# A change to a kernel

A Trainium2 kernel in raw Bass. Each change is traced through the code before it is run; then its result is given, and at the end why.

## The inputs

The reference program's inputs, by name, type and shape:

~~~text
x: float32 [4, 512, 256]
ctx_2048: float32 [4, 1024, 512]
mask_S_fk1: float32 [512]
mask_S_fk0: float32 [512]
L0_xattn_Wq: float32 [256, 1024]
L0_xattn_Wk: float32 [512, 1024]
L0_xattn_Wv: float32 [512, 1024]
L0_xattn_Wo: float32 [1024, 256]
L0_xattn_bo: float32 [256]
L0_xattn_token_indices_A: int32 [2]
L0_xattn_token_indices_B: int32 [2]
L1_xattn_wq: float32 [256, 256]
L1_xattn_wk: float32 [512, 64]
L1_xattn_wv: float32 [512, 64]
L1_xattn_wo: float32 [256, 256]
L1_xattn_norm_w: float32 [256]
L2_xattn_Wq: float32 [256, 1024]
L2_xattn_Wk: float32 [512, 1024]
L2_xattn_Wv: float32 [512, 1024]
L2_xattn_Wo: float32 [1024, 256]
L2_xattn_bo: float32 [256]
L2_xattn_token_indices_A: int32 [2]
L2_xattn_token_indices_B: int32 [2]
L3_xattn_Wq: float32 [256, 1024]
L3_xattn_Wk: float32 [512, 1024]
L3_xattn_Wv: float32 [512, 1024]
L3_xattn_Wo: float32 [1024, 256]
L3_xattn_bo: float32 [256]
L3_xattn_token_indices_A: int32 [2]
L3_xattn_token_indices_B: int32 [2]
~~~

## The kernel

This version passes the check below. Parts that the changes do not touch are left out, as marked.

~~~python
from contextlib import ExitStack
import concourse.bass as bass
from concourse import mybir
ALU = mybir.AluOpType
ACT = mybir.ActivationFunctionType
F32 = mybir.dt.float32
F16 = mybir.dt.float16
I32 = mybir.dt.int32
AX_X = mybir.AxisListType.X
P = 128
B, TQ, C = 4, 512, 256
TK, CT = 1024, 512
CQ, CK, KT, QT = C // P, CT // P, TK // P, TQ // P
LAYERS, PAIRS, HD, GD = 4, 8, 64, 16
STARTS = (0, PAIRS * B, (PAIRS + 4) * B, (2 * PAIRS + 4) * B)
N = (3 * PAIRS + 4) * B
# ... lines 17 to 22 left out
RING = 6
# ... lines 24 to 37 left out
ADDS = KT - 1
# ... lines 39 to 52 left out
def units(p):
    return KT * wides(p) + 2 * KT * groups(p)
# ... lines 55 to 58 left out
def has_values(p):
    return not G0 + B <= p < G1
# ... lines 61 to 72 left out
def late_queries(s):
    return s in (G0 - 2, G0 - 1)
# ... lines 75 to 77 left out
def block_bias(s, i):
    first = STARTS[3] - 2
# ... lines 80 to 113 left out
def added(kt):
    return max(kt, 1)
def bank_users():
    users = []
    def then(kind, p, bank=None):
        users.append((kind, p, (1 - users[-1][2] if users else 0) if bank is None else bank))
    for s in range(-2, N):
        now, nxt, far, past = 0 <= s < N, 0 <= s + 1 < N, 0 <= s + 2 < N, 0 <= s - 1 < N
# ... lines 122 to 127 left out
        if turned(s):
# ... lines 129 to 133 left out
            if far and not a:
                then("k0", s + 2, 1)
# ... lines 136 to 140 left out
            if far:
                then("q0", s + 2, 1 - a)
                if a:
                    then("k0", s + 2, 1)
                then("k1", s + 2, 0)
            if nxt:
                then("v0", s + 1, 1)
# ... lines 148 to 152 left out
            if nxt:
# ... lines 154 to 158 left out
        if not grouped(s):
            if s == -1:
                then("bias", 2)
                then("bias", 3)
            if rms_batch(s) is not None:
                then("ms", rms_batch(s), 0)
                then("pvb", s - 1, 1)
                then("k0", s + 2, 1)
# ... lines 167 to 188 stand in the diff
                then("pva", s)
            if past:
                then("out1", s - 1)
            if nxt and has_values(s + 1):
                then("v1", s + 1)
            if nxt and not grouped(s + 1):
                then("nm0", s + 1)
            if late_queries(s):
                then("q0", s + 2)
                then("q1", s + 2)
            if s == -2:
                then("bias", 0)
                then("bias", 1)
            continue
        if s == G0:
            then("pvb", s - 1, 0)
            then("k0", s + 2, 1)
            then("ms", rms_batch(s), 0)
            then("sum", s - 1, 0)
            then("v0", s + 1, 1)
# ... lines 209 to 211 left out
            then("k1", s + 2, 1)
# ... lines 213 to 215 left out
            then("q0", s + 2, 1)
# ... lines 217 to 223 left out
        if has_values(s + 2):
            then("k0", s + 2, 1)
            then("sum", s - 1, 0)
            then("k1", s + 2, 1)
# ... lines 228 to 250 left out
def build(nc, a, out):
    with ExitStack() as ctx:
        def sb(name, shape, dt):
            return ctx.enter_context(nc.sbuf_tensor(name, shape, dt))
        def sem(name):
            return ctx.enter_context(nc.semaphore(name))
        x32 = sb("x32", [P, CQ, B * TQ], F32)
        xh = sb("xh", [P, CQ, B * TQ], F16)
# ... lines 259 to 275 left out
        pt = sb("pt", [P, RING, 2 * TQ], F32)
        acc = sb("acc", [P, 2, 2 * TQ], F32)
# ... lines 278 to 293 left out
        ones = sb("ones_sb", [P, P], F32)
# ... lines 295 to 316 left out
        ps_sm = ctx.enter_context(nc.psum_tensor("ps_sm", [P, 2, HALF], F32))
# ... lines 318 to 320 left out
        s_x_in = [sem(f"s_x_in{b}") for b in range(B)]
        s_ctx_in = [sem(f"s_ctx_in{i}") for i in range(STAGES)]
        s_ctx_h = sem("s_ctx_h")
        s_ctx_l = [sem(f"s_ctx_l{b}") for b in range(B)]
# ... lines 325 to 331 left out
        s_init = sem("s_init")
        s_ext_k = sem("s_ext_k")
# ... lines 334 to 336 left out
        s_xs_h = sem("s_xs_h")
# ... lines 338 to 356 left out
        s_exp = sem("s_exp")
# ... lines 358 to 364 left out
        s_sum = sem("s_sum")
# ... lines 366 to 383 left out
        s_g_o = sem("s_g_o")
        s_ones = sem("s_ones")
        s_wv_in = sem("s_wv_in")
        s_wv_h = sem("s_wv_h")
# ... lines 388 to 393 stand in the diff
        s_end_rinv = sem("s_end_rinv")
        s_end_o = sem("s_end_o")
        s_end_o_h = sem("s_end_o_h")
        s_end_o_l0 = sem("s_end_o_l0")
        s_end_o_l1 = sem("s_end_o_l1")
        end_pv, end_sum = ps_sm[:, 0], ps_sm[:, 1]
# ... lines 400 to 404 left out
        def values_of(p):
            b = batch_of(p)
            if grouped(p) and b >= 2:
                return acc[:, b - 2, :].rearrange("p (k d) -> p k d", d=P)
# ... lines 409 to 412 left out
        def bias_in(n):
            return bank("bias", n) if n < 16 else ps_sm[:, 1]
# ... lines 415 to 429 left out
        def of_batch(t, b):
            return t[:, :, b * TQ:(b + 1) * TQ]
        block = ctx.enter_context(nc.Block())
        @block.sync
        def _(sp):
            def load_ctx(n):
                b, half = n // 2, n % 2
                if n >= STAGES:
                    sp.wait_ge(s_ctx_l[(n - STAGES) // 2], n % 2 + 1)
# ... lines 439 to 477 left out
            def load_x(b):
                sp.dma_start(of_batch(x32, b), of_batch(a["x_t"].rearrange("(c p) t -> p c t", p=P), b)
                             ).then_inc(s_x_in[b], 16)
# ... lines 481 to 511 left out
            for b in range(B - 1):
                sp.wait_ge(s_x, 2 * (N - B + b) + 2)
                sp.dma_start(of_batch(x_out, b), of_batch(x32, b)).then_inc(s_done, 16)
            for c in range(CQ):
                sp.wait_ge(s_x, 2 * (N - 1) + c + 1)
                sp.dma_start(of_batch(x_out, B - 1)[:, c], of_batch(x32, B - 1)[:, c]).then_inc(s_done, 16)
            sp.wait_ge(s_done, 16 * (B - 1 + CQ))
        @block.gpsimd
        def _(pool):
            G = nc.gpsimd
            def split_x_hi(layer, b):
                if layer == 0:
                    pool.wait_ge(s_x_in[b], 16)
                else:
                    done = STARTS[layer] - B + b
                    pool.wait_ge(s_x, 2 * done + 2)
                    pool.wait_ge(s_q, queries(done + 1))
                G.tensor_scalar(of_batch(xh, b), of_batch(x32, b), 1.0, None, ALU.mult).then_inc(s_xs_h, 1)
            def split_x_lo(layer, b):
                pool.wait_ge(s_xs_h, B * WIDE.index(layer) + b + 1)
                G.tensor_tensor(of_batch(xl, b), of_batch(x32, b), of_batch(xh, b), ALU.subtract).then_inc(s_xs, 1)
# ... lines 533 to 541 left out
            def context_lo(n):
                pool.wait_ge(s_ctx_h, n + 1)
                keys = slice(n % 2 * HALF, (n % 2 + 1) * HALF)
                G.tensor_tensor(ctx_l[:, n // 2, :, keys], stage[n % STAGES], ctx_h[:, n // 2, :, keys],
                                ALU.subtract).then_inc(s_ctx_l[n // 2], 1)
            def normed_lo(b):
                pool.wait_ge(s_xn_h, b + 1)
                pool.wait_ge(s_q, queries(G0 - B + b + 1))
                G.tensor_tensor(of_batch(xl, b), sq[:], of_batch(xh, b), ALU.subtract).then_inc(s_xs, 1)
            def add(p, kt):
                n = units(p) + kt
                total = acc[:, p % 2, :]
                pool.wait_ge(s_exp, n + 1)
                if kt == 1:
                    if p == 1:
                        pool.wait_ge(s_ctx_l[3], 2)
                    reaches(pool, s_sum, p - 1)
                    if G1 <= p < G1 + 2:
                        pool.wait_ge(s_pv, KT * (groups(p) + p - G1 - 1))
                    first = pt[:, (n - 1) % RING, :]
                else:
                    pool.wait_ge(s_acc, ADDS * wides(p) + kt - 1)
                    first = total
                G.tensor_tensor(total, first, pt[:, n % RING, :], ALU.add).then_inc(s_acc, 1)
            def sums_lo(p):
                pool.wait_ge(s_acc_h, splits(p) + 1)
                G.tensor_tensor(acc_l, acc[:, p % 2, :], acc_h, ALU.subtract).then_inc(s_acc_l, 1)
            def column_of_ones(p, half):
                pool.wait_ge(s_v_sb, values_before(p) + 1 + half)
                v = values_of(p)[:, half * 4:half * 4 + 4, :].rearrange("p k (g c) -> p k g c", c=GV)
                G.memset(v[:, :, :, GD:GD + 1], 1.0).then_inc(s_ones, 1)
            def normalize(p):
# ... lines 574 to 582 left out
                G.tensor_tensor(o, o, rinv[:], ALU.mult).then_inc(s_o, 1)
            def output_lo(p):
                pool.wait_ge(s_o_h, p + 1)
                reaches(pool, s_out, 2 * p)
                G.tensor_tensor(o_l[:], o_un[:, p % 2, :], o_h[:], ALU.subtract).then_inc(s_o_l, 1)
# ... lines 588 to 593 stand in the diff
                pool.wait_ge(s_end_o_h, 1)
                G.tensor_tensor(o_l[:, first], o_un[:, (N - 1) % 2, first], o_h[:, first], ALU.subtract
                                ).then_inc(s_end_o_l0, 1)
            for s in range(-2, N - 1):
# ... lines 598 to 609 stand in the diff
                splitting = s >= 0 and far and layer_of(s + 2) != GROUPED and s + 2 - STARTS[layer_of(s + 2)] < B
                if splitting:
                    split_x_hi(layer_of(s + 2), batch_of(s + 2))
                if past and split_sums(s - 1):
                    sums_lo(s - 1)
                if splitting:
                    split_x_lo(layer_of(s + 2), batch_of(s + 2))
                if summing:
                    add(s, 1)
                    add(s, 2)
                if turned(s):
                    add(s, 3)
# ... lines 622 to 626 left out
                if summing and not turned(s):
                    add(s, 3)
                if summing:
                    add(s, 4)
                if rms_batch(s) is not None and s <= G0:
                    normed_lo(rms_batch(s))
                if summing:
                    add(s, 5)
                    if s - STARTS[layer_of(s)] < B:
                        add_bo(layer_of(s), batch_of(s))
                    add(s, 6)
                    add(s, 7)
                if grouped(s + 1) and has_values(s + 1):
# ... lines 640 to 643 left out
        def _(pe):
            MM = nc.tensor.matmul
# ... lines 646 to 691 left out
            def project_k(p, half, part=None):
                b, r, w = batch_of(p), set_of(p) % 2, GK0 if grouped(p) else WK0
                keys = slice(half * HALF, (half + 1) * HALF)
                if part != 1:
                    pe.wait_ge(s_w_l, set_of(p) + 1)
                    pe.wait_ge(s_ctx_l[b], half + 1)
                    take(f"k{half}", p)
                chunks = range(CK) if part is None else range(2 * part, 2 * part + 2)
                done = products(
                    bank(f"k{half}", p),
                    [(w_h[:, r, w + c * P:w + (c + 1) * P], w_l[:, r, w + c * P:w + (c + 1) * P],
                      ctx_h[:, b, c, keys], ctx_l[:, b, c, keys]) for c in chunks], part != 1, part != 0)
                if part != 0:
                    done.then_inc(s_k, 1)
            def project_q(p, tile):
                b, r, n = batch_of(p), set_of(p) % 2, 2 * P if grouped(p) else P
                pe.wait_ge(s_w_l, set_of(p) + 1)
                pe.wait_ge(s_xs, B * layer_of(p) + b + 1)
                dst = take(f"q{tile}", p)
                cols = [slice(WQ0 + c * n + tile * P, WQ0 + c * n + (tile + 1) * P) for c in range(CQ)]
                products(dst, [(w_h[:, r, cols[c]], w_l[:, r, cols[c]], of_batch(xh, b)[:, c], of_batch(xl, b)[:, c])
                               for c in range(CQ)]).then_inc(s_q, 1)
            def project_v(p, half, tiles=range(4)):
                b = batch_of(p)
                if grouped(p):
                    pe.wait_ge(s_wv_l, 1)
                    wh, wl = wv_h, wv_l
                else:
                    wh, wl = w_h[:, set_of(p) % 2, WV0:], w_l[:, set_of(p) % 2, WV0:]
                if 0 in tiles:
                    take(f"v{half}", p)
                dst = bank(f"v{half}", p)
                for k in tiles:
                    kt = slice((half * 4 + k) * P, (half * 4 + k + 1) * P)
                    last = products(dst[:, k * P:(k + 1) * P],
                                    [(ctx_h[:, b, c, kt], ctx_l[:, b, c, kt], wh[:, c * P:(c + 1) * P],
                                      wl[:, c * P:(c + 1) * P]) for c in range(CK)])
                if 3 in tiles:
                    last.then_inc(s_v, 1)
# ... lines 731 to 736 left out
            def maxima(p, u):
# ... lines 738 to 747 left out
                if p == G0 and KT <= u < KT + 2:
                    pe.wait_ge(s_exp, units(G0))
                elif p == G1 + 1 and u == 0:
                    pe.wait_ge(s_exp, units(G1))
# ... lines 752 to 776 left out
            def scores(p, i):
# ... lines 778 to 784 left out
                for side in range(2):
                    kt = 2 * i + side
# ... lines 787 to 792 left out
                pe.wait_ge(s_ext_k, 1 + WIDE.index(layer))
                buf = 1 if layer == 2 else 0
                for j in range(4):
                    kt, rows = 2 * i + j % 2, slice(32 * j, 32 * j + 32)
# ... lines 797 to 800 left out
            def extra_scores(p, i):
                reaches(pe, s_exp, units(p) + 2 * i)
                if i == 0:
# ... lines 804 to 806 left out
                    pe.wait_ge(s_ext_k, 1 + WIDE.index(layer_of(p)))
                buf = 1 if layer_of(p) == 2 else 0
                for j in range(4):
                    kt, rows = 2 * i + j % 2, slice(32 * j, 32 * j + 32)
                    MM(ps_st[:, j % 2, j // 2, :], ext_k[rows, buf, kt * P:(kt + 1) * P], ext_q[rows, p % 2, :],
                       start=True, stop=False)
            def turned_scores(p, i):
# ... lines 814 to 817 left out
                for side in range(2):
                    kt = 2 * i + side
# ... lines 820 to 825 left out
            def group_scores(p, j):
                kt, tile, r = j // 2, j % 2, p % 3
                if p == G0 and j == 0:
                    pe.wait_ge(s_max, units(p + 1))
                else:
                    pe.wait_ge(s_exp, units(p) + j)
# ... lines 832 to 838 left out
            def group_attend(p, kt):
                pe.wait_ge(s_exp, units(p) + 2 * kt + 2)
                pe.wait_ge(s_ones, 2 * batch_of(p) + 1 + kt // 4)
# ... lines 842 to 850 left out
            def attend(p, part):
                pe.wait_ge(s_exp, units(p) + 4 * part + 4)
                pe.wait_ge(s_v_sb, values_before(p) + 1 + part)
                dst = take("pvb" if part else "pva", p)
                for k in range(4):
                    kt = part * 4 + k
# ... lines 857 to 860 left out
            def sums(p):
                if grouped(p):
# ... lines 863 to 867 left out
                    last.then_inc(s_sum, 1)
                    return
                if split_sums(p):
# ... lines 871 to 876 left out
                    last.then_inc(s_sum, 1)
                    return
                pe.wait_ge(s_acc, ADDS * (wides(p) + 1))
# ... lines 880 to 883 left out
                last.then_inc(s_sum, 1)
            def rows_of_reciprocals(p):
                pe.wait_ge(s_r_x, groups(p) + 1)
                dst = take("rb", p)
                for t in range(QT):
                    last = MM(dst[:, t * P:(t + 1) * P], rinv[:, t * P:(t + 1) * P], unit[:], start=True, stop=True)
                last.then_inc(s_rb, 1)
            def mean_squares(b):
                pe.wait_ge(s_sq, b + 1)
                dst = take("ms", b)
                for c in range(CQ):
                    last = MM(dst, ones[:], sq[:, c, :], start=c == 0, stop=c == CQ - 1)
                last.then_inc(s_ms, 1)
            def bias_matrix(n):
                w, (t, half) = n // 8, piece(n % 8)
                pe.wait_ge(s_ext_k, w + 1)
                buf = 1 if WIDE[w] == 2 else 0
                if n < 16:
                    take("bias", n)
                MM(bias_in(n), bias_q[0:32, t * P:(t + 1) * P], ext_k[0:32, buf, half * HALF:(half + 1) * HALF],
                   start=True, stop=True).then_inc(s_bias, 1)
            def wide_slot(s):
                now, nxt, far, past = 0 <= s < N, 0 <= s + 1 < N, 0 <= s + 2 < N, 0 <= s - 1 < N
# ... lines 907 to 910 left out
                def score_block(i):
                    peak()
                    if s == -1 and i < 3:
                        bias_matrix(2 * i + 2)
                    if now:
                        scores(s, i)
                    peak()
                    if s == -1 and i < 3:
                        bias_matrix(2 * i + 3)
                score_block(0)
                if rms_batch(s) is not None:
                    mean_squares(rms_batch(s))
                if past and not grouped(s - 1):
# ... lines 924 to 943 stand in the diff
                    attend(s, 0)
                if past:
                    project_out(s - 1, 1)
                score_block(3)
                if nxt and not grouped(s + 1):
                    project_v(s + 1, 1, range(0, 2))
                    rows_of_maxima(s + 1, 0)
                    project_v(s + 1, 1, range(2, 4))
                elif nxt and has_values(s + 1):
                    project_v(s + 1, 1)
                if late_queries(s):
                    project_q(s + 2, 0)
                    project_q(s + 2, 1)
                if s == -2:
                    pe.wait_ge(s_const, 16 * N_CONST)
                    pe.wait_ge(s_init, 1)
                    bias_matrix(0)
                    bias_matrix(1)
            def turned_slot(s):
                nxt, far, past = s + 1 < N, s + 2 < N, 0 <= s - 1
                places = iter(passes(s))
                def score_block(i):
                    extra_scores(s, i)
                    opening, n = next(places), block_bias(s, i)
                    if n is not None:
                        p, u = opening[0]
                        pe.wait_ge(s_max, units(p) + u)
                        bias_matrix(n)
                    for p, u in opening:
                        maxima(p, u)
                    turned_scores(s, i)
                    if n is not None:
                        pe.wait_ge(s_bias_sb, n + 1)
                    for p, u in next(places):
                        maxima(p, u)
                score_block(0)
                if far and splits_x(s):
                    project_k(s + 2, 0)
# ... lines 982 to 1024 left out
            def group_slot(s):
                first, last = s == G0, s == G1 - 1
                if first:
                    first_group_slot()
                for i in range(20 if last else 16):
# ... lines 1030 to 1063 left out
                    keyed = has_values(s + 2)
                    if i in (4, 5) and keyed:
                        project_k(s + 2, 0, i - 4)
                    if i == 7:
                        sums(s - 1)
                    if i in (7, 8) and keyed:
                        project_k(s + 2, 1, i - 7)
# ... lines 1071 to 1074 left out
                    if i == 10 + keyed:
                        if has_values(s + 1) and not last:
                            project_v(s + 1, 0)
                        if early_bias(s) is not None:
                            bias_matrix(early_bias(s))
                    if i == 11 + keyed:
                        project_q(s + 2, 0)
                    if i == 12 + keyed and has_values(s + 1) and not last:
                        project_v(s + 1, 1)
                    if i == 13 + keyed and grouped(s + 2):
                        project_q(s + 2, 1)
# ... lines 1086 to 1089 left out
                    if last and i == 17:
                        project_v(s + 1, 0)
                if last:
                    group_attend(s, 6)
                    project_v(s + 1, 1)
                    rows_of_maxima(s + 1, 0)
                    group_attend(s, 7)
            def last_attend(*tiles):
                p = N - 1
                for kt in tiles:
                    pe.wait_ge(s_exp, units(p) + kt + 1)
                    pe.wait_ge(s_v_sb, values_before(p) + 1 + kt // 4)
                    for h in range(2):
                        last = MM(end_pv[h * HD:(h + 1) * HD, :], values_of(p)[:, kt, h * HD:(h + 1) * HD],
# ... lines 1104 to 1113 stand in the diff
                extra_scores(p, 0)
                turned_scores(p, 0)
                attend(p - 1, 1)
                extra_scores(p, 1)
                turned_scores(p, 1)
                sums(p - 1)
                pe.wait_ge(s_max, units(N))
# ... lines 1121 to 1131 left out
                for half, ready in enumerate((s_end_o_l0, s_end_o_l1)):
                    cols = slice(half * (TQ // 2), (half + 1) * (TQ // 2))
# ... lines 1134 to 1139 left out
            for s in range(-2, N - 1):
                if grouped(s):
                    group_slot(s)
                elif turned(s):
# ... lines 1144 to 1148 left out
        def _(act):
            A = nc.scalar.activation
# ... lines 1151 to 1155 left out
            def context_hi(n):
                act.wait_ge(s_ctx_in[n % STAGES], 16 * (1 + n // STAGES))
                keys = slice(n % 2 * HALF, (n % 2 + 1) * HALF)
                A(ctx_h[:, n // 2, :, keys], stage[n % STAGES], ACT.Copy).then_inc(s_ctx_h, 1)
            def weights_hi(w):
# ... lines 1161 to 1176 left out
                else:
                    A(w_h[:, r], w_raw[:], ACT.Copy, scale=WS).then_inc(s_w_h, 1)
            def group_values_hi():
                act.wait_ge(s_wv_in, 16)
                A(wv_h, wv_raw, ACT.Copy, scale=WS).then_inc(s_wv_h, 1)
            def wo_hi(w):
                act.wait_ge(s_wo_in, 16 * (w + 1))
                reaches(act, s_out, 2 * B * w)
                A(wo_h[:], wo_raw[:], ACT.Copy, scale=WS).then_inc(s_wo_h, 1)
            def keys_hi(p, half):
# ... lines 1187 to 1189 left out
                if grouped(p):
                    A(k_h[:, r, keys], bank(f"k{half}", p), ACT.Copy, scale=flags[:, FLAG_GK:FLAG_GK + 1]
                      ).then_inc(s_k_h, 1)
                else:
                    A(k_h[:, r, keys], bank(f"k{half}", p), ACT.Copy, scale=1 / WS).then_inc(s_k_h, 1)
            def queries_hi(p, tile=0):
                act.wait_ge(s_q, queries(p) + 1 + tile)
                if grouped(p):
                    act.wait_ge(s_q_l, queries(p) + tile)
                    A(q_part[:], bank(f"q{tile}", p), ACT.Copy, scale=flags[:, FLAG_GQ:FLAG_GQ + 1]).then_inc(s_q_h, 1)
                else:
                    reaches(act, s_st, units(p - 2))
                    A(q_h[:, p % 3, :], bank("q0", p), ACT.Copy, scale=QS).then_inc(s_q_h, 1)
            def values(p, half):
                act.wait_ge(s_v, values_before(p) + 1 + half)
                if grouped(p) and batch_of(p) >= 2:
                    act.wait_ge(s_sum, p - 3)
                elif grouped(p):
                    act.wait_ge(s_pvb if half else s_pva, wides(p - 2) + 1)
                elif G1 <= p < G1 + 2:
                    act.wait_ge(s_pv, KT * (groups(p - B) + 1))
                else:
                    reaches(act, s_pvb if half else s_pva, wides(p - 2) + 1 if p >= 2 else 0)
                A(values_of(p)[:, half * 4:half * 4 + 4, :], bank(f"v{half}", p).rearrange("p (k d) -> p k d", k=4),
                  ACT.Copy, scale=VS / WS).then_inc(s_v_sb, 1)
            def exponentials(p, j):
                n = units(p) + j
                act.wait_ge(s_st, n + 1)
                if n >= RING:
# ... lines 1219 to 1225 stand in the diff
                        act.wait_ge(s_pvb if k >= 4 else s_pva, wides(q) + 1)
                        act.wait_ge(s_acc, ADDS * wides(q) + added(k))
                else:
                    act.wait_ge(s_ctx_l[(STAGES + n // 2) // 2], (STAGES + n // 2) % 2 + 1)
                src = ps_sm[:] if grouped(p) else ps_st[:, j % 2]
                A(pt[:, n % RING, :], src.rearrange("p h q -> p (h q)"), ACT.Exp).then_inc(s_exp, 1)
            def sums_hi(p):
                act.wait_ge(s_acc, ADDS * (wides(p) + 1))
                reaches(act, s_sum, p)
                if p == G1:
                    act.wait_ge(s_xs, 2 * B)
                A(acc_h, acc[:, p % 2, :], ACT.Copy).then_inc(s_acc_h, 1)
            def sums_out(p):
                if grouped(p):
                    act.wait_ge(s_rb, groups(p) + 1)
                    A(rinv[:], bank("rb", p), ACT.Copy).then_inc(s_sum_sb, 1)
                    return
                act.wait_ge(s_sum, p + 1)
                reaches(act, s_o, p)
                A(rinv[:], bank("sum", p), ACT.Copy).then_inc(s_sum_sb, 1)
            def reciprocals_out(p):
                act.wait_ge(s_r_q, groups(p) + 1)
                reaches(act, s_o, p)
                A(rinv[:].rearrange("p (n d) -> p n d", d=GV), r_q[:].unsqueeze(2).broadcast_to([P, QT * GH, GV]), ACT.Copy
                  ).then_inc(s_r_x, 1)
            def first_half_out(p):
                act.wait_ge(s_pva, wides(p) + 1)
                reaches(act, s_o_l, p - 1)
                A(o_un[:, p % 2, :], bank("pva", p), ACT.Copy).then_inc(s_pva_sb, 1)
            def group_out(p):
                act.wait_ge(s_pv, KT * (groups(p) + 1))
                reaches(act, s_o_l, p - 1)
                A(o_un[:, p % 2, :], bank("pv", p), ACT.Copy).then_inc(s_g_o, 1)
            def columns_of_maxima(p):
                reaches(act, s_nm, queries(p))
                if grouped(p):
                    act.wait_ge(s_comb, groups(p) + 1)
                    act.wait_ge(s_st, units(G0))
                    A(nmg_w.rearrange("p t h n -> p (t h) n"),
                      nmg_min.unsqueeze(2).broadcast_to([P, QT * GH, HD]), ACT.Copy).then_inc(s_nm16, 1)
                else:
                    act.wait_ge(s_max, units(p) + KT)
                    A(nm_w[:].rearrange("p t h n -> p (t h) n"),
                      nmx[:, 1].rearrange("p t h -> p (t h)").unsqueeze(2).broadcast_to([P, 2 * QT, HD]), ACT.Copy
                      ).then_inc(s_nm16, 1)
            def output_hi(p):
                act.wait_ge(s_o, p + 1)
                reaches(act, s_out, 2 * p)
                A(o_h[:], o_un[:, p % 2, :], ACT.Copy).then_inc(s_o_h, 1)
            def squares(b):
                act.wait_ge(s_x, 2 * (G0 - B + b) + 2)
                act.wait_ge(s_sum, G0 - 3)
                reaches(act, s_xs, B * GROUPED + b)
                A(sq[:], of_batch(x32, b), ACT.Square, scale=C ** -0.5).then_inc(s_sq, 1)
            def root_mean_squares(b):
                act.wait_ge(s_ms, b + 1)
                reaches(act, s_xn, b)
                if b >= 2:
                    A(v_rms[:], bank("ms", b), ACT.Copy).then_inc(s_ms_sb, 1)
                    act.wait_ge(s_ms_sb, b - 1)
                link(A(y_rms[:], means_of(b), ACT.Ln, bias=flags[:, FLAG_EPS:FLAG_EPS + 1]))
                A(y_rms[:], y_rms[:], ACT.Exp, scale=-0.5).then_inc(s_rsqrt, 1)
            def normed_hi(b):
                act.wait_ge(s_xn, b + 1)
                act.wait_ge(s_q, queries(G0 - B + b + 1))
                A(of_batch(xh, b), sq[:], ACT.Copy).then_inc(s_xn_h, 1)
            def bias_out(n):
                w, (t, half) = n // 8, piece(n % 8)
                act.wait_ge(s_bias, n + 1)
                if WIDE[w] == 2:
                    act.wait_ge(s_v, values_before(G0 + B))
                elif WIDE[w] == 3:
                    act.wait_ge(s_max, units(STARTS[3] - 1) + n % 8 + 1)
                A(bias_m[:, t, half * HALF:(half + 1) * HALF], bias_in(n), ACT.Copy).then_inc(s_bias_sb, 1)
# ... lines 1300 to 1308 stand in the diff
                    for n in parts:
                        context_hi(n)
                def bias(*parts):
                    for n in parts:
                        bias_out(n)
# ... lines 1314 to 1320 left out
                if s == G0 - 1:
                    group_values_hi()
                if past and split_sums(s - 1):
                    sums_hi(s - 1)
# ... lines 1325 to 1356 stand in the diff
                    exponentials(s, 5)
                    if s % B == 0 and set_of(s) + 1 < N // B:
                        weights_hi(set_of(s) + 1)
                    if rms_batch(s) is not None:
                        normed_hi(rms_batch(s))
                    first_half_out(s)
                if nxt and not grouped(s + 1):
# ... lines 1364 to 1367 left out
                if nxt and has_values(s + 1):
                    values(s + 1, 1)
                if late_queries(s):
                    queries_hi(s + 2)
                    queries_hi(s + 2, 1)
                if rms_batch(s + 1) is not None:
                    squares(rms_batch(s + 1))
                if s == -2:
# ... lines 1376 to 1382 stand in the diff
                nxt, far, past = s + 1 < N, s + 2 < N, 0 <= s - 1
                def block_bias_out(i):
                    if block_bias(s, i) is not None:
                        bias_out(block_bias(s, i))
# ... lines 1387 to 1396 left out
                if far and splits_x(s):
# ... lines 1398 to 1403 left out
                if far:
                    queries_hi(s + 2)
# ... lines 1406 to 1410 left out
                if nxt:
                    values(s + 1, 0)
                exponentials_of(2)
                if s % B == 0 and set_of(s) + 1 < N // B:
# ... lines 1415 to 1417 left out
                if nxt:
                    columns_of_maxima(s + 1)
                exponentials_of(3)
                if nxt:
                    values(s + 1, 1)
                if s % B == 0:
                    wo_hi(set_of(s))
            def group_slot(s):
                first, last = s == G0, s == G1 - 1
# ... lines 1427 to 1495 left out
            def last_slot():
# ... lines 1497 to 1508 left out
                for half in range(2):
                    cols = slice(half * (TQ // 2), (half + 1) * (TQ // 2))
                    act.wait_ge(s_end_o, half + 1)
                    A(o_h[:, cols], o_un[:, p % 2, cols], ACT.Copy).then_inc(s_end_o_h, 1)
# ... lines 1513 to 1521 left out
        def _(dve):
# ... lines 1523 to 1532 left out
            def context_lo(n):
                dve.wait_ge(s_ctx_h, n + 1)
                keys = slice(n % 2 * HALF, (n % 2 + 1) * HALF)
                V.tensor_tensor(ctx_l[:, n // 2, :, keys], stage[n % STAGES], ctx_h[:, n // 2, :, keys],
                                ALU.subtract).then_inc(s_ctx_l[n // 2], 1)
            def weights_lo(w):
                r = w % 2
                dve.wait_ge(s_w_h, w + 1)
                if layer_of_set(w) == GROUPED:
                    for c in range(CQ):
                        cc = slice(WQ0 + c * 2 * P, WQ0 + (c + 1) * 2 * P)
                        last = split_lo(w_l[:, r, cc], w_raw[:, cc], norm_w[:, c:c + 1], w_h[:, r, cc])
                    if w == G0 // B:
                        cc = slice(GK0, GK0 + CK * P)
                        last = split_lo(w_l[:, r, cc], w_raw[:, cc], WS, w_h[:, r, cc])
                    last.then_inc(s_w_l, 1)
                else:
                    split_lo(w_l[:, r], w_raw[:], WS, w_h[:, r]).then_inc(s_w_l, 1)
# ... lines 1551 to 1556 left out
            def token_rows(w, step):
                buf = 1 if w == 1 else 0
                if w == 1:
                    dve.wait_ge(s_init, 1)
                elif w == 2:
                    dve.wait_ge(s_st, units(G0))
                    dve.wait_ge(s_bias, 8)
                    dve.wait_ge(s_xs, 2 * B)
                if step:
                    dve.wait_ge(s_tok, 4 * w + step)
                def equal(i):
                    return tok_f[:, w, i:i + 1]
                if step == 0:
                    last = V.tensor_scalar(own_t, iota[:], equal(0), None, ALU.is_equal)
                elif step == 1:
                    last = V.tensor_scalar(other_t, iota[:], equal(2), None, ALU.is_equal)
                elif step == 2:
                    last = V.scalar_tensor_tensor(own_t, iota[:], equal(1), own_t, ALU.is_equal, ALU.max)
                elif step == 3:
                    last = V.scalar_tensor_tensor(other_t, iota[:], equal(3), other_t, ALU.is_equal, ALU.max)
                else:
                    V.scalar_tensor_tensor(ext_k[:, buf, :], own_t, flag(FLAG_M), other_t, ALU.add, ALU.is_gt
                                           ).then_inc(s_ext_k, 1)
                    dve.wait_ge(s_ext_k, w + 1)
                    return
                last.then_inc(s_tok, 1)
            def keys_lo(p, half):
                r, keys = p % 3, slice(half * HALF, (half + 1) * HALF)
                dve.wait_ge(s_k_h, values_before(p) + 1 + half)
                if G1 <= p < G1 + 3:
                    dve.wait_ge(s_kb, 16 * builds_before(G1))
                to = all_keys(batch_of(p), half) if grouped(p) else k_l[:, r, keys]
                split_lo(to, bank(f"k{half}", p), 1 / WS, k_h[:, r, keys]).then_inc(s_k_l, 1)
            def queries_lo(p, tile=0):
                dve.wait_ge(s_q_h, queries(p) + 1 + tile)
                if grouped(p):
                    dve.wait_ge(s_st, units(p - 2))
                    split_lo(queries_in(p, tile), bank(f"q{tile}", p), GQS, q_part[:]).then_inc(s_q_l, 1)
                else:
                    split_lo(q_l[:, p % 3, :], bank("q0", p), QS, q_h[:, p % 3, :]).then_inc(s_q_l, 1)
# ... lines 1597 to 1622 left out
            def group_rows(p, tile):
                dve.wait_ge(s_nm, queries(p) + 1 + tile)
                q = queries_in(p, tile)
                V.scalar_tensor_tensor(q, bank(f"nm{tile}", p), flag(FLAG_GM), q, ALU.mult, ALU.add).then_inc(s_tile, 1)
            def extra_rows(p):
                dve.wait_ge(s_nm, queries(p) + 1)
                reaches(dve, s_st, units(p - 1))
                V.scalar_tensor_tensor(ext_q[:, p % 2, :], bank("nm0", p), flag(FLAG_M), bias_q[:], ALU.mult, ALU.add
                                       ).then_inc(s_ext_q, 1)
            def second_half(p):
# ... lines 1633 to 1635 left out
                V.tensor_tensor(o, bank("pvb", p), o, ALU.add).then_inc(s_o_un, 1)
            def reciprocal_by_query(p):
                dve.wait_ge(s_sum, p + 1)
# ... lines 1639 to 1643 left out
            def add_out(p, c):
# ... lines 1645 to 1648 left out
                xs = x32[:, c, batch_of(p) * TQ:(batch_of(p) + 1) * TQ]
                V.scalar_tensor_tensor(xs, bank(f"out{c}", p), 1 / (WS * VS), xs, ALU.mult, ALU.add).then_inc(s_x, 1)
            def normed(b):
# ... lines 1652 to 1654 left out
                link(V.scalar_tensor_tensor(ms, ms, EPS, y_rms[:], ALU.add, ALU.mult))
                link(V.scalar_tensor_tensor(ms, ms, -0.5, y_rms[:], ALU.mult, ALU.mult))
                link(V.scalar_tensor_tensor(ms, ms, 1.5, y_rms[:], ALU.add, ALU.mult))
                for c in range(CQ):
                    last = V.tensor_tensor(sq[:, c, :], of_batch(x32, b)[:, c], ms, ALU.mult)
# ... lines 1660 to 1678 stand in the diff
                def peak():
                    for p, u in next(places):
                        maxima(p, u)
                peak()
                peak()
                if past and (s - 1) % B == 0:
                    wo_lo(set_of(s - 1))
                for w, start in ((1, 8), (2, G1 + 4)):
                    if start <= s < start + 5:
                        token_rows(w, s - start)
                if past and not grouped(s - 1):
                    second_half(s - 1)
                elif past:
                    reciprocal_by_query(s - 1)
                if s == G0 - 1:
                    group_values_lo()
# ... lines 1695 to 1716 stand in the diff
                    weights_lo(set_of(s) + 1)
                peak()
                if past:
                    add_out(s - 1, 1)
                peak()
                if nxt and not grouped(s + 1):
                    extra_rows(s + 1)
                if late_queries(s):
                    queries_lo(s + 2)
                    queries_lo(s + 2, 1)
            def turned_slot(s):
                nxt, far, past = s + 1 < N, s + 2 < N, 0 <= s - 1
# ... lines 1729 to 1736 left out
                for w, start in ((1, 8), (2, G1 + 4)):
                    if start <= s < start + 5:
                        token_rows(w, s - start)
                if far and splits_x(s):
                    keys_lo(s + 2, 0)
                if past and not grouped(s - 1):
                    second_half(s - 1)
                elif past:
# ... lines 1745 to 1749 left out
                if far:
                    queries_lo(s + 2)
                    if not splits_x(s):
                        keys_lo(s + 2, 0)
# ... lines 1754 to 1769 left out
            def group_slot(s):
                first, last = s == G0, s == G1 - 1
# ... lines 1772 to 1781 left out
                for i in range(16):
                    if first:
# ... lines 1784 to 1790 left out
                        if i == 15:
                            queries_lo(s + 2, 1)
# ... lines 1793 to 1802 left out
                    if i == 6 and keyed:
                        keys_lo(s + 2, 0)
                    if i == 9 and keyed:
                        keys_lo(s + 2, 1)
                    if i == 12 + keyed:
                        queries_lo(s + 2)
                    if i == 14 + keyed and grouped(s + 2):
                        queries_lo(s + 2, 1)
                    if not last:
                        maxima(s + 1, i)
                    elif i % 2 == 0:
# ... lines 1814 to 1824 left out
                if not first:
                    add_out(s - 1, 0)
                if s % B == 0:
                    weights_lo(set_of(s) + 1)
                if last:
                    add_out(s - 1, 1)
# ... lines 1831 to 1854 stand in the diff
                dve.wait_ge(s_end_pv, KT)
                dve.wait_ge(s_o_l, p - 1)
                for half in range(2):
                    cols = slice(half * (TQ // 2), (half + 1) * (TQ // 2))
                    V.reciprocal(rinv[:, cols], end_sum[:, cols]).then_inc(s_end_rinv, 1)
# ... lines 1860 to 1865 left out
                for c in range(CQ):
                    dve.wait_ge(s_out, 2 * p + c + 1)
                    xs = x32[:, c, batch_of(p) * TQ:(batch_of(p) + 1) * TQ]
                    V.scalar_tensor_tensor(xs, end_out[:, c], 1 / (WS * VS), xs, ALU.mult, ALU.add).then_inc(s_x, 1)
            for s in range(-2, N - 1):
                if grouped(s):
                    group_slot(s)
                elif turned(s):
# ... lines 1874 to 1877 left out
def constants(np):
# ... lines 1879 to 1882 left out
    flags[:, FLAG_GQ] = GQS * (rows % HD // GD == 2)
    flags[:, FLAG_GK] = (rows >= HD) / WS
    flags[:, FLAG_EPS] = EPS
    flags[:, FLAG_GM] = rows % HD == 3 * GD
# ... lines 1887 to 1931 left out
~~~

## The check

Each version is built for the chip and then run in the instruction-level simulator with its race detector on. The run must end, and the outputs must be finite and agree with the reference within bounds. A version can fail by a data race, a semaphore race, a deadlock, NaN or inf, wrong values, a read of memory that it has not written, or a refusal by the build. The simulator fills memory that was never written with NaN and refuses most reads of bytes that still belong to an earlier tile. The race detector takes semaphore waits and drains, with what follows from them, as order. Queue order serves between TensorE's matmuls and transposes, except in the row-tile case below; on another engine it does not order a compute instruction's write after an earlier compute instruction's read, whatever the distance. It also counts as data races, when nothing orders them, two engines on one PSUM bank and 32-partition quadrant, reads included; two matmuls from different row tiles of one tiling mode into one bank and quadrant; and two Pool instructions in which different Q7 cores both read or both write the same 16 partitions, the cores being counted from each operand's start partition. A wait on an engine's compute instruction covers its earlier compute instructions. Most reads of SBUF or PSUM bytes last written under another tensor's name are refused, padding included.

## Change 1, to the kernel above

~~~diff
--- before.py
+++ after.py
@@ -167,22 +167,29 @@
             else:
                 if past:
                     then("sum" if grouped(s - 1) else "pvb", s - 1)
-                if far:
+                if s == -1:
+                    then("v0", s + 1)
+                elif far:
                     then("k0", s + 2)
-            if s == -1:
-                then("bias", 4)
-                then("bias", 5)
+            if s < 0:
+                if s == -1:
+                    then("bias", 4)
+                    then("bias", 5)
+                    then("k0", s + 2)
+                then("q0", s + 2)
+                if s == -1:
+                    then("bias", 6)
+                    then("bias", 7)
+                then("k1", s + 2)
             if past:
                 then("rb" if grouped(s - 1) else "sum", s - 1)
-            if nxt and has_values(s + 1):
-                then("v0", s + 1)
-            if far:
-                then("k1", s + 2)
-                if not late_queries(s):
-                    then("q0", s + 2)
-            if s == -1:
-                then("bias", 6)
-                then("bias", 7)
+            if s >= 0:
+                if nxt and has_values(s + 1):
+                    then("v0", s + 1)
+                if far:
+                    then("k1", s + 2)
+                    if not late_queries(s):
+                        then("q0", s + 2)
             if past:
                 then("out0", s - 1)
             if now:
@@ -388,6 +395,7 @@
         s_wv_l = sem("s_wv_l")
         s_tok = sem("s_tok")
         s_done = sem("s_done")
+        s_end_add_g = sem("s_end_add_g")
         s_end_add = sem("s_end_add")
         s_end_pv = sem("s_end_pv")
         s_end_sum = sem("s_end_sum")
@@ -588,6 +596,16 @@
             def last_slot():
                 q = N - 2
                 sums_lo(q)
+                for kt in range(1, 4):
+                    n, total = units(N - 1) + kt, acc[:, (N - 1) % 2, :]
+                    pool.wait_ge(s_exp, n + 1)
+                    if kt == 1:
+                        pool.wait_ge(s_sum, N - 2)
+                        first = pt[:, (n - 1) % RING, :]
+                    else:
+                        pool.wait_ge(s_end_add_g, kt - 1)
+                        first = total
+                    G.tensor_tensor(total, first, pt[:, n % RING, :], ALU.add).then_inc(s_end_add_g, 1)
                 normalize(q)
                 output_lo(q)
                 first = slice(0, TQ // 2)
@@ -598,12 +616,10 @@
                 now, far, past = 0 <= s < N, 0 <= s + 2 < N, 0 <= s - 1
                 summing = now and not grouped(s)
                 if s == -2:
-                    split_x_hi(0, 0)
+                    pool.wait_ge(s_ext_k, 1)
                     split_x_lo(0, 0)
                     context_lo(2)
-                    context_lo(3)
                 elif s == -1:
-                    split_x_hi(0, 1)
                     split_x_lo(0, 1)
                     for n in range(4, 8):
                         context_lo(n)
@@ -924,20 +940,29 @@
                     attend(s - 1, 1)
                 elif past:
                     sums(s - 1)
-                if far:
+                if s == -1:
+                    project_v(s + 1, 0)
+                elif far:
                     project_k(s + 2, 0)
                 score_block(1)
                 if past and not grouped(s - 1):
                     sums(s - 1)
                 elif past:
                     rows_of_reciprocals(s - 1)
-                if nxt and has_values(s + 1):
-                    project_v(s + 1, 0)
-                if far:
+                if s < 0:
+                    if s == -1:
+                        project_k(s + 2, 0)
+                    project_q(s + 2, 0)
+                    score_block(2)
                     project_k(s + 2, 1)
-                    if not late_queries(s):
-                        project_q(s + 2, 0)
-                score_block(2)
+                else:
+                    if nxt and has_values(s + 1):
+                        project_v(s + 1, 0)
+                    if far:
+                        project_k(s + 2, 1)
+                        if not late_queries(s):
+                            project_q(s + 2, 0)
+                    score_block(2)
                 if past:
                     project_out(s - 1, 0)
                 if now:
@@ -1104,10 +1129,13 @@
                                   pt[:, (units(p) + kt) % RING, h * TQ:(h + 1) * TQ], start=kt == 0, stop=kt == KT - 1)
                     last.then_inc(s_end_pv, 1)
             def last_sums():
-                pe.wait_ge(s_end_add, ADDS)
-                for h in range(2):
-                    last = MM(end_sum[h * HD:(h + 1) * HD, :], ones[:, 0:HD], acc[:, (N - 1) % 2, h * TQ:(h + 1) * TQ],
-                              start=True, stop=True)
+                pe.wait_ge(s_end_add_g, 3)
+                for i in range(2):
+                    if i:
+                        pe.wait_ge(s_end_add, 3)
+                    for h in range(2):
+                        last = MM(end_sum[h * HD:(h + 1) * HD, :], ones[:, 0:HD],
+                                  acc[:, (N - 1 + i) % 2, h * TQ:(h + 1) * TQ], start=i == 0, stop=i == 1)
                 last.then_inc(s_end_sum, 1)
             def last_slot():
                 p = N - 1
@@ -1219,7 +1247,7 @@
                     q, k = owner(n - RING)
                     if q == N - 1:
                         act.wait_ge(s_end_pv, k + 1)
-                        act.wait_ge(s_end_add, added(k))
+                        act.wait_ge(s_end_add_g, added(k))
                     elif grouped(q):
                         act.wait_ge(s_pv, KT * groups(q) + k // 2 + 1)
                     else:
@@ -1300,9 +1328,13 @@
             for dst, name in ((tok_i, "tokens"), (mask_t, "masks"), (flags[:], "flags"), (iota[:], "iota"),
                               (norm_w[:], "norm_w")):
                 act.dma_start(dst, a[name]).then_inc(s_early, 16)
+            def split_x_hi(b):
+                act.wait_ge(s_x_in[b], 16)
+                A(of_batch(xh, b), of_batch(x32, b), ACT.Copy).then_inc(s_xs_h, 1)
             context_hi(0)
             weights_hi(0)
             context_hi(1)
+            split_x_hi(0)
             def wide_slot(s):
                 now, nxt, far, past = 0 <= s < N, 0 <= s + 1 < N, 0 <= s + 2 < N, 0 <= s - 1 < N
                 def context(*parts):
@@ -1325,32 +1357,37 @@
                 elif grouped(s - 1):
                     reciprocals_out(s - 1)
                 if s == -1:
+                    split_x_hi(1)
                     bias(2, 3)
+                    values(s + 1, 0)
+                    context(4)
+                    bias(4, 5)
                 if far:
                     keys_hi(s + 2, 0)
+                if s < 0:
+                    queries_hi(s + 2)
                 if s == -2:
                     context(2)
                 elif s == -1:
+                    bias(6, 7)
                     context(5)
-                    bias(4, 5)
                 if now:
                     exponentials(s, 2)
                     exponentials(s, 3)
                 if past:
                     sums_out(s - 1)
-                if nxt and has_values(s + 1):
+                if s >= 0 and nxt and has_values(s + 1):
                     values(s + 1, 0)
                 if far:
                     keys_hi(s + 2, 1)
                 if past:
                     output_hi(s - 1)
-                if far:
+                if s >= 0 and far:
                     if not late_queries(s):
                         queries_hi(s + 2)
                 if s == -2:
                     context(3)
                 elif s == -1:
-                    bias(6, 7)
                     context(6, 7)
                 if now:
                     exponentials(s, 4)
@@ -1376,7 +1413,6 @@
                     act.wait_ge(s_early, 16 * N_EARLY)
                     act.wait_ge(s_init, 1)
                     bias(0, 1)
-                    context(4)
                 if now and s % B == 0:
                     wo_hi(set_of(s))
             def turned_slot(s):
@@ -1660,19 +1696,21 @@
                 last.then_inc(s_xn, 1)
             V.memset(ones[:], 1.0)
             V.memset(ones_h[:], 1.0)
+            context_lo(0)
             dve.wait_ge(s_early, 16 * N_EARLY)
             link(V.tensor_scalar(norm_w[:], norm_w[:], WS, None, ALU.mult))
             link(V.tensor_copy(tok_f[:], tok_i))
             link(V.tensor_scalar(tok_w, tok_f[:], 0.0, float(TK), ALU.is_lt, ALU.mult))
             link(V.tensor_tensor(tok_f[:], tok_f[:], tok_w, ALU.add))
+            weights_lo(0)
+            for step in range(5):
+                token_rows(0, step)
+            context_lo(1)
             link(V.tensor_scalar(mask_t, mask_t, -1.0, 1.0, ALU.mult, ALU.add))
             link(V.tensor_scalar(mask_t, mask_t, -SUPPRESS, None, ALU.mult))
             link(V.tensor_copy(bias_q[:], mask_t))
             link(V.tensor_scalar(sq[:, 1, :], bias_q[:], flag(FLAG_LO), None, ALU.mult))
             V.tensor_tensor(bias_q[:], mask_t, sq[:, 1, :], ALU.subtract).then_inc(s_init, 1)
-            context_lo(0)
-            weights_lo(0)
-            context_lo(1)
             def wide_slot(s):
                 now, nxt, far, past = 0 <= s < N, 0 <= s + 1 < N, 0 <= s + 2 < N, 0 <= s - 1 < N
                 places = iter(passes(s))
@@ -1695,22 +1733,26 @@
                 if rms_batch(s) is not None:
                     normed(rms_batch(s))
                 peak()
-                if far:
+                if s != -1 and far:
                     keys_lo(s + 2, 0)
-                if s == -2:
-                    dve.wait_ge(s_init, 1)
-                    for step in range(5):
-                        token_rows(0, step)
                 peak()
                 if past and not grouped(s - 1):
                     reciprocal(s - 1, 0)
                     reciprocal(s - 1, 1)
-                if far:
+                if s < 0:
+                    if s == -1:
+                        dve.wait_ge(s_ctx_l[1], 1)
+                        context_lo(3)
+                        keys_lo(s + 2, 0)
+                    queries_lo(s + 2)
+                elif far:
                     keys_lo(s + 2, 1)
                 peak()
-                if far and not late_queries(s):
+                if s >= 0 and far and not late_queries(s):
                     queries_lo(s + 2)
                 peak()
+                if s < 0:
+                    keys_lo(s + 2, 1)
                 if past:
                     add_out(s - 1, 0)
                 if now and s % B == 0 and set_of(s) + 1 < N // B:
@@ -1831,24 +1873,21 @@
                     extra_rows(s + 1)
             def last_add(kt):
                 p = N - 1
-                n, total = units(p) + kt, acc[:, p % 2, :]
+                n, total = units(p) + kt, acc[:, (p - 1) % 2, :]
                 dve.wait_ge(s_exp, n + 1)
-                if kt == 1:
-                    dve.wait_ge(s_sum, p - 1)
+                if kt == 5:
+                    dve.wait_ge(s_sum, p)
                     first = pt[:, (n - 1) % RING, :]
                 else:
-                    dve.wait_ge(s_end_add, kt - 1)
+                    dve.wait_ge(s_end_add, kt - 5)
                     first = total
                 V.tensor_tensor(total, first, pt[:, n % RING, :], ALU.add).then_inc(s_end_add, 1)
             def last_slot():
                 p = N - 1
-                last_add(1)
                 second_half(p - 1)
-                last_add(2)
-                last_add(3)
                 reciprocal(p - 1, 0)
                 reciprocal(p - 1, 1)
-                for kt in range(4, 8):
+                for kt in range(5, 8):
                     last_add(kt)
                 dve.wait_ge(s_o, p)
                 dve.wait_ge(s_end_sum, 1)
~~~

### Trace

1. Hunks in order.
 - `bank_users`: slots -2 and -1 get a new order.
 - New semaphore `s_end_add_g`.
 - Pool `last_slot`: adds 1 to 3 on `acc[:, 1]`.
 - Pool slots -2/-1: loses `split_x_hi` and `context_lo(3)`, gains a wait on `s_ext_k`.
 - PE `wide_slot`: projections reordered for s < 0.
 - `last_sums`: four matmuls over both `acc` halves.
 - ACT `exponentials`: waits on `s_end_add_g`.
 - ACT: gains `split_x_hi(0)` and `split_x_hi(1)`; values, queries, bias and context calls reordered.
 - DVE start: `context_lo(0)`, `weights_lo(0)` and `token_rows(0)` come before the mask chain.
 - DVE slots -2/-1: reordered, with `context_lo(3)` added.
 - `last_add`: kt 5 to 7 into `acc[:, (p - 1) % 2]`.

2. Does the bank list match PE's order?
 - List, slot -2: k0(0), q0(0), k1(0), bias0, bias1.
 - PE, slot -2: `project_k(0,0)`, `project_q(0,0)`, `project_k(0,1)`, bias 0, 1. Equal.
 - List, slot -1: bias2, bias3, v0(0), bias4, bias5, k0(1), q0(1), bias6, bias7, k1(1), v1(0), nm0(0).
 - PE, slot -1: block 0 (bias 2, 3), `project_v(0,0)`, block 1 (4, 5), `project_k(1,0)`, `project_q(1,0)`, block 2 (6, 7), `project_k(1,1)`. Equal.
 - In the `s >= 0` branch both keep v0, k1, q0. The number of users before slot 0 is unchanged, so bank parity there is too.

3. Can the evacuations deadlock in slot -1? Alternation gives bias5 the bank of v0(0), bias6 that of k0(1), bias7 that of q0(1), and k1(1) that of bias6.
 - ACT runs bias(2,3), values(0,0), context 4, bias(4,5), keys_hi(1,0), queries_hi(1), bias(6,7), context 5, keys_hi(1,1).
 - DVE runs four peaks, `context_lo(3)`, keys_lo(1,0), queries_lo(1), two peaks, keys_lo(1,1), two peaks.
 - PE has two peaks in each block, so q0(1) is issued after peak 4 and before peak 5, where DVE wants it.
 - bias6 and bias7 then find their banks free, and nm0 finds keys_lo(1,1) ahead of `extra_rows(0)`. No cycle appears.
 - Slot -2 runs k0, q0, k1 on PE, ACT and DVE alike.

4. Are `s_k`, `s_q`, `s_v` and `s_bias` counts still met by the right unit? Keys stay (0,0), (0,1), (1,0), (1,1), queries 0, 1, values (0,0), (0,1), and bias 0 to 7. `project_v(0,0)` has no context wait of its own, but PE has already waited for `s_ctx_l[0]` at 2 in `project_k(0,1)`. Counts agree.

5. Two engines now increment `s_ctx_l[1]`: Pool for piece 2, DVE for piece 3. DVE first runs `dve.wait_ge(s_ctx_l[1], 1)`, so the increments are ordered. `context_lo(3)` also waits for `s_ctx_h` at 4, which ACT reaches in slot -2. PE's wait at 1 needs only piece 2. The moved `context(4)` leaves the ACT context order 0 to 7 intact.

6. `s_xs_h` has ACT increments 1 and 2, then Pool ones. Pool's first `split_x_hi` is for batch 2 at s = 0, after its `split_x_lo(0,1)` waited for `s_xs_h` at 2. Ordered. ACT Copy from fp32 SBUF to fp16 SBUF is legal. PE reads `xh` after `s_xs`, which follows that wait.

7. Can Pool's `s_ext_k` wait hang? `token_rows(0)` depends on the early DMAs, `s_w_h` and DVE's own `s_tok`, none of them on Pool. ACT issues those DMAs before `context_hi(0)` and supplies `weights_hi(0)`. It closes.

8. A supply question: ACT waits for `s_x_in[1]` before bias(2,3), and DVE's `context_lo(3)` needs peaks that PE reaches only after those banks are freed. If sync queued `load_x(1)` behind the load of piece 7, which reuses the buffer of piece 3, a cycle would exist. That queue's order is left out. Batch 1's x is needed for pair 1 and piece 7 only for batch 3, but the printed lines do not settle it.

9. DVE start: does the token work disturb the mask chain? `own_t`, `other_t` and `mask_t` are views defined in left-out lines. Had `other_t` shared bytes with `sq[:, 1, :]`, step 4 reads it and `dve.wait_ge(s_ext_k, w + 1)` follows, so the later `sq` write comes after. For w == 1, `dve.wait_ge(s_init, 1)` covers the reverse direction. An overlap of `mask_t` with `own_t` would be fatal, but no line shows one. `tok_f` is linked before use, steps wait on `s_tok`, and `bias_q` readers are behind `s_init` through PE.

10. Tail arithmetic: N = 112, p = 111.
 - Pool sums pt 0 to 3 into `acc[:, 1]` after `s_sum` >= 110, so pair 109's sums have been read.
 - DVE sums pt 4 to 7 into `acc[:, 0]` after `s_sum` >= 111, so pair 110's are finished, Pool's `sums_lo` having fed them.
 - Running totals wait on `s_end_add_g` 1, 2 and `s_end_add` 1, 2. Nothing is dropped or counted twice.

11. `last_sums` reads `acc[:, 111 % 2]` = 1 with start, then `acc[:, 112 % 2]` = 0 with stop, after counts 3 and 3. Heads land on partitions 0-63 and 64-127. The PSUM page of the Trainium skill puts the cleared region at bank times written quadrants, so head 1's start leaves head 0's bits alone, and both second matmuls accumulate. The contraction takes all 128 rows, so no row tiles differ. `end_pv` is another bank.

12. Slot reuse: units 6 and 7 overwrite pt of k = 0 and 1, and `added` gives 1 for each. Pool's first add reads both, so `s_end_add_g` >= 1 suffices; `s_end_pv` covers PE. DVE's slots 4 to 7 are not overwritten later.

13. Does putting Pool's adds before `normalize` close a loop through ACT? Formerly DVE did adds 1 to 3 before `reciprocal`. If `normalize` waits for that reciprocal, as its use of `rinv` requires, it already depended on exponentials 1 to 3. `sums_lo` still comes first and feeds sums(110), so DVE's wait is served. No new cycle.

14. Weighing: every printed order, count and sum agrees. The riskiest new access is DVE's write to `acc[:, 0]`, closed by `dve.wait_ge(s_sum, p)`. What remains open is the left-out aliasing of `mask_t` and the sync load order. The forecast is a pass.

Verdict before the run: it passes the check (chance of passing: 77 in 100).

### Result

The version passed the check. It also gave the right result on a Trainium2 chip.

## Why change 1 passed

A near version failed with a semaphore race:

~~~text
SemaphoreRace: DVE (I-44315) increments semaphore 112:s_ctx_l1 from 1 to 2 and is not ordered after SP (I-76)'s wait for it >= 1, which can be met by Pool (I-410) (incremented it to 1) and also by this update: on hardware the wait may pass after either.
~~~

From that version to this one:

~~~diff
--- before.py
+++ after.py
@@ -1742,4 +1742,5 @@
                 if s < 0:
                     if s == -1:
+                        dve.wait_ge(s_ctx_l[1], 1)
                         context_lo(3)
                         keys_lo(s + 2, 0)
~~~

The easiest place to break was the semaphore for batch 1's context pieces. Pool used to split pieces 2 and 3. The change removes Pool's `context_lo(3)` and gives it to DVE, so `s_ctx_l[1]` has two engines counting it: Pool for piece 2, DVE for piece 3. The line that keeps it right is `dve.wait_ge(s_ctx_l[1], 1)`, directly before DVE's `context_lo(3)`. DVE's increment then always follows Pool's, so any wait for 1 is met by Pool's.

The near version lacks only that line. Its message names DVE (I-44315) raising the semaphore from 1 to 2 while SP (I-76) waits for `>= 1`, which Pool (I-410) or DVE could meet. That wait is likely the one in `load_ctx`, `sp.wait_ge(s_ctx_l[(n - STAGES) // 2], n % 2 + 1)`, where n is even. It guards the reuse of a staging buffer: passed on DVE's count alone, it could let a load overwrite piece 2 before Pool had read it (not run).

The message supplies the rule: an increment that could also meet a wait must be ordered after it, or after the intended one. DVE's wait on `s_ctx_h` orders it only after ACT's split.

The tail holds likewise: Pool's total goes to `acc[:, 1]`, DVE's to `acc[:, 0]` after `dve.wait_ge(s_sum, p)`, and `last_sums` waits for both counts of 3.

The trace in hindsight. Step 5 decided it: it saw two engines on `s_ctx_l[1]` and closed that with the line the near version lacks. It weighed PE's wait at 1 but left out SP's, the one in the message; the same line covers both. Step 14 ranked DVE's write to `acc[:, 0]` as riskiest, though the near run shows the semaphore was a live risk.

The recount agrees: N = 112, `s_sum` waits of 110 and 111, adds over pt 0 to 3 and 4 to 7.

Steps 8, 9 and 13 rested on left-out lines: the sync load order, the aliasing of `mask_t` and `own_t`, and the waits in `normalize`. The pass and the correct chip result settle these doubts for this version.

To carry over. When one of two increments of a semaphore moves to another engine, list the waits for the lower count on every engine, the DMA queue's buffer-reuse waits included, and check that the second increment is ordered after the first one or after each of those waits.
